# A change to a kernel

A Trainium2 kernel in raw Bass. Each change is traced through the code before it is run; then its result is given, and at the end why.

## The inputs

From the reference program:

~~~python
kernel_name = 'mk_gnn_resnorm_d4_gnn_r64_f388a5'
~~~

The reference program's inputs, by name, type and shape:

~~~text
x: float32 [50000, 256]
src: int32 [12500]
dst: int32 [12500]
edge_attr_64: float32 [12500, 64]
L0_gnn_W1: float32 [256, 8, 32]
L0_gnn_a_src1: float32 [8, 32]
L0_gnn_a_dst1: float32 [8, 32]
L0_gnn_b1: float32 [256]
L0_gnn_W2: float32 [256, 1, 256]
L0_gnn_a_src2: float32 [1, 256]
L0_gnn_a_dst2: float32 [1, 256]
L0_gnn_b2: float32 [256]
L1_gnn_Wq: float32 [256, 256]
L1_gnn_bq: float32 [256]
L1_gnn_Wk: float32 [256, 256]
L1_gnn_bk: float32 [256]
L1_gnn_Wv: float32 [256, 256]
L1_gnn_bv: float32 [256]
L2_gnn_W1: float32 [320, 256]
L2_gnn_b1: float32 [256]
L2_gnn_W2: float32 [256, 256]
L2_gnn_b2: float32 [256]
L2_gnn_Wg: float32 [320, 256]
L2_gnn_bg: float32 [256]
L2_gnn_gamma: float32 [256]
L2_gnn_beta: float32 [256]
L3_gnn_W_in: float32 [256, 256]
L3_gnn_b_in: float32 [256]
L3_gnn_W_out: float32 [256, 256]
L3_gnn_b_out: float32 [256]
~~~

## The kernel

This version passes the check below. Parts that the changes do not touch are left out, as marked.

~~~python
import itertools
from contextlib import ExitStack, contextmanager
import numpy as np
import concourse.bass as bass
from concourse import mybir
P = 128
F32 = mybir.dt.float32
I32 = mybir.dt.int32
ALU = mybir.AluOpType
ACT = mybir.ActivationFunctionType
AXX = mybir.AxisListType.X
BIG = 1e30
EPS = 1e-5
OFF_TABLE = 65536.0
STEPS = 6
class Stage:
# ... lines 17 to 23 left out
    def sb(self, name, shape, dt=F32, n=None):
        if n is None:
            return self.ctx.enter_context(self.nc.sbuf_tensor(self.tag + name, shape, dt))
        return [self.ctx.enter_context(self.nc.sbuf_tensor(f"{self.tag}{name}{i}", shape, dt)) for i in range(n)]
    def ps(self, name, n):
        return [self.ctx.enter_context(self.nc.psum_tensor(f"{self.tag}{name}{i}", [P, 512], F32)) for i in range(n)]
    def sem(self, name, n=None):
        got = [self.nc.alloc_semaphore(self.tag + (name if n is None else f"{name}{i}")) for i in range(n or 1)]
        self.sems += got
        return got[0] if n is None else got
# ... lines 34 to 43 left out
    def __init__(self, eng, sem, per=None, turn=0):
        self.eng, self.sem, self.per = eng, sem, per
# ... lines 46 to 53 left out
def heads(ap, h):
    return ap.rearrange("p (h j) -> p h j", h=h)
# ... lines 56 to 62 left out
        self.N, self.D = a["x"].shape
        self.T = T = a["key_rows"].shape[0]
        self.R = R = T * P
        self.early = 36
        self.H, self.DE = 8, a["edge_attr_t"].shape[0]
        D, H = self.D, self.H
# ... lines 69 to 80 left out
        self.ends = dram("ends", [T, 2, D])
        sb = lambda name, shape, dt=F32: ctx.enter_context(nc.sbuf_tensor(name, shape, dt))
# ... lines 83 to 95 left out
        self.ident = sb("ident", [P, P])
# ... lines 97 to 100 left out
        self.upper = sb("upper", [T, T])
# ... lines 102 to 108 left out
        self.real = sb("real", [P, 1])
        sb = lambda name, shape, dt=F32: edge_ctx.enter_context(nc.sbuf_tensor(name, shape, dt))
# ... lines 111 to 140 left out
    def __init__(self, net, st, H, banks=4):
        T = net.T
        self.net, self.T = net, T
# ... lines 144 to 146 left out
        self.ends = st.sb("seg_ends", [T, 2, H])
# ... lines 148 to 150 left out
        self.bank = st.ps("seg_bank", banks)
# ... lines 152 to 155 left out
        T, net, nc, bank = self.T, self.net, self.net.nc, self.bank
# ... lines 157 to 181 left out
        T, net, nc, m = self.T, self.net, self.net.nc, n * P
        V = nc.vector
# ... lines 184 to 195 left out
        T, net, nc, m = self.T, self.net, self.net.nc, n * P
        V = nc.vector
# ... lines 198 to 208 left out
        T, net, nc, m = self.T, self.net, self.net.nc, n * P
        V = nc.vector
# ... lines 211 to 224 left out
        T, net, nc, m = self.T, self.net, self.net.nc, n * P
        V = nc.vector
# ... lines 227 to 243 left out
def setup(net):
    nc, a, T, D, H, C, N, R = net.nc, net.a, net.T, net.D, net.H, net.C, net.N, net.R
    with Stage(nc) as st:
# ... lines 247 to 272 left out
        chain = st.sem("dve_chain")
# ... lines 274 to 280 left out
        bank = st.ps("setup_bank", 4)
# ... lines 282 to 350 left out
        def _(act):
# ... lines 352 to 355 left out
            for m in range(C):
                mv = nc.scalar.activation(w1t[:, m, :], bank[m][:, 0:D], ACT.Copy)
            mv.then_inc(w1t_ready, 1)
            act.wait_ge(transposed, 2)
            for c in range(C):
                mv = nc.scalar.activation(net.w12[:, c, :], bank[2 + c][:, 0:D], ACT.Copy)
# ... lines 362 to 486 left out
def ln_stats(net, dve, chain, j, S, ready, parts, var, slots=None):
    V = net.nc.vector
# ... lines 489 to 511 left out
    return net.nc.scalar.activation(out, x, ACT.Identity, bias=s[:, 12 + i:13 + i], scale=s[:, 20 + i:21 + i])
# ... lines 513 to 529 left out
class Unmet:
    G, POWERS, POWERED = 2, 4, 8
    def __init__(self, net, ctx, tag, units):
        nc = net.nc
        self.net, self.nc, self.D, self.C, self.N, self.tag, self.ctx = net, nc, net.D, net.C, net.N, tag, ctx
        self.rows = self.G * P
        self.units = units
        G, C, D = self.G, net.C, net.D
# ... lines 538 to 542 left out
        self.S = self.sb("small", [P, 48], 2)
# ... lines 544 to 550 left out
    def sb(self, name, shape, n=None):
        if n is None:
            return self.ctx.enter_context(self.nc.sbuf_tensor(f"{self.tag}_{name}", shape, F32))
        return [self.ctx.enter_context(self.nc.sbuf_tensor(f"{self.tag}_{name}{i}", shape, F32)) for i in range(n)]
    def sem(self, name):
        return self.nc.alloc_semaphore(f"{self.tag}_{name}")
# ... lines 557 to 560 left out
    def past(eng, sem, value):
        if not isinstance(value, int) or value > 0:
            eng.wait_ge(sem, value)
# ... lines 564 to 575 left out
    def scales(self, act, j, u):
        act.wait_ge(self.scaled, j * 2 + (u + 1))
        for g in range(self.G):
            sc = self.nc.scalar.activation(self.Z[u][:, g, :], self.net.bc["gamma"][:], ACT.Identity, bias=self.S[u][:, self.POWERED + g:self.POWERED + g + 1],
                                           scale=self.S[u][:, self.POWERED + 2 + g:self.POWERED + g + 3])
# ... lines 581 to 586 left out
        V, s = self.nc.vector, self.S[u]
# ... lines 588 to 591 left out
        V = self.nc.vector
        ch = Chain(dve, self.z_chain, 6, j * 2 + u)
# ... lines 594 to 602 left out
        V, s = self.nc.vector, self.S[u]
# ... lines 604 to 626 left out
class Dense(Unmet):
# ... lines 628 to 635 left out
        G, C, D = self.G, net.C, net.D
# ... lines 637 to 639 left out
        self.V = self.sb("powers", [P, 16], 2)
        self.powered = self.sem("powered")
        self.xt_in = [self.sem(f"xt_loaded{u}") for u in range(2)]
        self.stored = [self.sem(f"stored{u}") for u in range(2)]
# ... lines 644 to 687 left out
    def silu(self, act, j, u):
        act.wait_ge(self.hidden_made, j * 2 + (u + 1))
        self.past(act, self.out_made, j * 2 + u)
        for m in range(self.C):
            mv = self.nc.scalar.activation(self.HT[:, m, :], self.hd[:, 2 * m * P:2 * (m + 1) * P], ACT.Silu, bias=self.net.cols[:, 1, m:m + 1])
# ... lines 693 to 698 left out
    def scales(self, act, j, u):
        v, i = self.powers_of(j, u, self.FIRST)
        act.wait_ge(self.powered, i)
        for g in range(self.G):
            sc = self.nc.scalar.activation(self.Z[u][:, g, :], self.net.bc["gamma"][:], ACT.Identity, bias=v[:, 8 + g:9 + g],
                                           scale=v[:, 10 + g:11 + g])
# ... lines 705 to 716 left out
        V = self.nc.vector
# ... lines 718 to 723 left out
        V, s = self.nc.vector, self.S[u]
# ... lines 725 to 729 left out
        V, s = self.nc.vector, self.S[u]
# ... lines 731 to 828 left out
class Sources(Unmet):
    POWERS, POWERED = 6, 44
    def __init__(self, net, ctx):
        super().__init__(net, ctx, "s", net.T // 2)
        G, D = self.G, net.D
        self.X1 = self.sb("x1_rows", [P, G, D], 2)
        self.X2 = self.sb("x2_rows", [P, G, D], 2)
        self.H = self.sb("h_rows", [P, G, D], 2)
# ... lines 837 to 854 left out
        net, D = self.net, self.D
# ... lines 856 to 862 left out
    def x_rows(self, act, j, u):
# ... lines 864 to 866 left out
        for g in range(self.G):
            self.nc.scalar.activation(self.X1[u][:, g, :], self.U[u][:, g, :], ACT.Copy, scale=self.S[u][:, 42 + g:43 + g])
            mv = self.nc.scalar.activation(self.X2[u][:, g, :], self.U[u][:, g, :], ACT.Copy, scale=self.S[u][:, 44 + g:45 + g])
# ... lines 870 to 880 left out
        V, s = self.nc.vector, self.S[u]
# ... lines 882 to 885 left out
def project1(net):
    nc, a, D, C, T, H, R = net.nc, net.a, net.D, net.C, net.T, net.H, net.R
    NX, NH, AHEAD = 6, 4, 4
    with Stage(nc) as st:
        src = Sources(net, st.ctx)
        X = st.sb("a_x", [P, 2, D], n=NX)
# ... lines 892 to 895 left out
        EQ = st.sb("a_equal", [P, P], n=NH)
# ... lines 897 to 905 left out
        past = src.past
# ... lines 907 to 1064 left out
def softmax(net, layer):
    nc, T, H = net.nc, net.T, net.H
# ... lines 1067 to 1069 left out
    with Stage(nc) as st:
        wide = max(n, 2)
        L = st.sb("sm_logits", [T, wide * P])
        S = st.sb("sm_own", [T, wide * P])
        W = st.sb("sm_work", [T, wide * P])
        seg = Segments(net, st, wide)
        bank = st.ps("sm_bank", 4)
        rows_ready, rows_moved, exp_ask, exp_done, w_ready, cols_ready, chain = (st.sem(f"sm_{x}") for x in (
# ... lines 1078 to 1168 left out
class Search:
    TILES, NB = 4, 2
    def __init__(self, net, st):
        T, W = net.T, self.TILES
        self.net, self.nc, self.st = net, net.nc, st
# ... lines 1174 to 1177 left out
        self.before = st.sb("k_before", [T, P + 1])
# ... lines 1179 to 1187 left out
        self.keys_in, self.cleared, self.chain, self.steps_ready, self.reached, self.spread, self.counted, self.rows_chain = (
            st.sem(f"k_{n}") for n in ("keys_loaded", "cleared", "chain", "steps_ready", "reached", "spread", "counted", "rows_chain"))
    def load(self, sp):
        T = self.net.T
# ... lines 1192 to 1197 left out
        V, ch = self.nc.vector, Chain(dve, self.chain)
# ... lines 1199 to 1218 left out
        V, ch = self.nc.vector, Chain(dve, self.rows_chain)
        row, net = self.net.src_rep, self.net
# ... lines 1221 to 1247 left out
    def count(self, act, g):
        if g < self.groups:
# ... lines 1250 to 1253 left out
            for k in range(W):
                t = g * W + k
                for i in range(2):
                    ct = self.nc.scalar.activation(self.junk[g % self.NB][:, 2 * k + i, 0:P - 1], bank[:, k * P + 1:(k + 1) * P], ACT.Sign, bias=self.node[:, 1 + i, t:t + 1],
                                                   scale=-1.0, accum_out=self.signs[:, i, t:t + 1])
            ct.then_inc(self.counted, 1)
def gat1(net):
    nc, D, T, R, H = net.nc, net.D, net.T, net.R, net.H
    G, NB = 2, 4
    N = T // G
    with Stage(nc) as st:
        EQ = st.sb("b_equal", [P, G, P], n=NB)
        X = st.sb("b_x", [P, G, 2, D], n=NB)
        M = st.sb("b_messages", [P, G, 2, D], n=2)
        O = st.sb("b_out", [P, G, D], n=3)
        EF = st.sb("b_ends", [T, 2, D])
        prod = st.sb("b_products", [P, 2, H, T])
        find = Search(net, st)
        eq_in, x_in = (st.sem(f"b_{n}", NB) for n in ("eq_loaded", "x_loaded"))
        ends_out, stored = (st.sem(f"b_{n}", m) for n, m in (("ends_stored", 3), ("out1_stored", 3)))
        ends_in, scattered, msg_ready, summed, o_ready, dots_chain = (st.sem(f"b_{n}") for n in (
            "ends_loaded", "scattered", "messages_ready", "summed", "out1_ready", "dots_chain"))
        sums = st.ps("b_sums", 2)
        past = Unmet.past
        two = lambda bank: bank[:, :].rearrange("p (g d) -> p g d", g=G)
# ... lines 1279 to 1331 left out
        def _(dve):
# ... lines 1333 to 1343 left out
            def join(k):
                if 0 <= k <= N:
                    dve.wait_ge(summed, k + 1)
                    past(dve, stored[k % 3], 16 * (k // 3))
                    past(dve, ends_out[k % 3], 16 * (k // 3))
                    if k == N:
                        V.tensor_tensor(O[k % 3][0:T, 0, :], sums[k % 2][0:T, 0:D], EF[:, 1, :], ALU.add).then_inc(o_ready, 1)
                    else:
                        V.tensor_tensor(O[k % 3][:], two(sums[k % 2]), M[k % 2][:, :, 1, :], ALU.add).then_inc(o_ready, 1)
# ... lines 1353 to 1370 left out
class Softmax2:
    def __init__(self, net, st):
        T = net.T
        self.net, self.nc = net, net.nc
        self.L = st.sb("sm_logits", [T, P])
        self.S = st.sb("sm_own", [T, P])
# ... lines 1377 to 1379 left out
        self.bank = st.ps("sm_bank", 2)
        self.rows_ready, self.rows_moved, self.exp_ask, self.exp_done, self.w_ready, self.cols_ready, self.chain = (st.sem(f"sm_{x}") for x in (
            "rows_ready", "rows_moved", "exp_ask", "exp_done", "weights_ready", "cols_ready", "dve_chain"))
    def rows(self, pe, dots_ready, value):
        pe.wait_ge(dots_ready, value)
        T = self.net.T
        for k in range(5):
            mm = self.nc.tensor.transpose(self.bank[k // 4][0:T, k % 4 * P:(k % 4 + 1) * P], self.net.dots2[:, k, :], self.net.ident[:])
        mm.then_inc(self.rows_ready, 1)
    def cols(self, pe):
        T = self.net.T
# ... lines 1391 to 1395 left out
        T = self.net.T
# ... lines 1397 to 1407 left out
        self.ch = Chain(dve, self.chain)
# ... lines 1409 to 1411 left out
        V, ch, L, S, W, dots, T = self.nc.vector, self.ch, self.L, self.S, self.W, self.dots, self.net.T
# ... lines 1413 to 1425 left out
        V, ch, L, S, W = self.nc.vector, self.ch, self.L, self.S, self.W
# ... lines 1427 to 1439 left out
        V, ch, L, S, W = self.nc.vector, self.ch, self.L, self.S, self.W
# ... lines 1441 to 1455 left out
    nc, D, T = net.nc, net.D, net.T
# ... lines 1457 to 1469 left out
        past = Unmet.past
# ... lines 1471 to 1539 left out
def gat2(net):
    nc, a, D, C, T, R = net.nc, net.a, net.D, net.C, net.T, net.R
    G, NB = 2, 3
    N = T // G
    with Stage(nc) as st:
        EQ = st.sb("d_equal", [P, G, P], n=NB)
        O = st.sb("d_out1", [P, G, D], n=NB)
        X = st.sb("d_x", [P, G, D], n=NB)
        A = st.sb("d_agg", [P, G, D], n=2)
        XT = st.sb("d_xt", [P, C, G * P], n=2)
        Y = st.sb("d_y", [P, G, D], n=3)
        S = st.sb("d_small", [P, 32], n=4)
        EF = st.sb("d_ends", [T, 2, D])
        eq_in, o_in, x_in = (st.sem(f"d_{n}", NB) for n in ("eq_loaded", "out1_loaded", "x_gathered"))
        ends_out, stored = (st.sem(f"d_{n}", m) for n, m in (("ends_stored", 2), ("x1_stored", 3)))
        (ends_in, scattered, cleared, weighted_ready, summed, agg_ready, b_ready, tp_made, xt_ready, projected, y_ready, chain, var, dev, shift, x1_ready) = (
            st.sem(f"d_{n}") for n in ("ends_loaded", "scattered", "x_cleared", "weighted", "summed", "agg_ready", "x_biased", "transposed", "xt_ready",
                                       "projected", "y_ready", "dve_chain", "var_ready", "dev_ready", "shift_ready", "x1_ready"))
        sums, tps, prs = (st.ps(f"d_ps_{n}", 2) for n in ("sums", "t", "p"))
        TURNS = N + 5
        past = Unmet.past
        tiles = lambda tab, k: tab[k * G * P:(k + 1) * G * P, :].rearrange("(g p) d -> p g d", p=P)
        two = lambda bank: bank[:, :].rearrange("p (g d) -> p g d", g=G)
        def rows(k):
            return (P, G) if k < N else (T, 1)
        block = st.ctx.enter_context(nc.Block())
        @block.sync
        def _(sp):
            def load(k):
                if k < N:
                    past(sp, summed, k - NB + 1)
                    sp.dma_start(EQ[k % NB][:], net.eq_tab[k * G:(k + 1) * G, :, :].rearrange("g p e -> p g e")).then_inc(eq_in[k % NB], 16)
                    past(sp, agg_ready, k - NB + 1)
                    sp.dma_start(O[k % NB][:], tiles(net.out1, k)).then_inc(o_in[k % NB], 16)
            def store_ends(k):
                if 0 <= k < N:
                    sp.wait_ge(agg_ready, k + 1)
                    sp.dma_start(net.ends[k * G:(k + 1) * G, :, :].rearrange("g r d -> r g d"), A[k % 2][0:2, :, :]).then_inc(ends_out[k % 2], 16)
            def store(k):
                if 0 <= k < N:
                    sp.wait_ge(x1_ready, k + 1)
                    sp.dma_start(tiles(net.x1, k), Y[k % 3][:]).then_inc(stored[k % 3], 16)
            for k in range(2):
                load(k)
            for i in range(TURNS):
                load(i + 2)
                store_ends(i - 1)
                if i == N:
                    for u in range(2):
                        sp.wait_ge(ends_out[u], 16 * (N // 2))
                    sp.dma_start(EF[:], net.ends[:, :, :]).then_inc(ends_in, 16)
                store(i - 4)
        @block.gpsimd
        def _(gp):
            def get(k):
                if k <= N:
                    past(gp, y_ready, k - NB + 1)
                if k < N:
                    for g in range(G):
                        t = k * G + g
                        gather(net, X[k % NB][:, g, :], a["x"], net.index[:, t, 1:2]).then_inc(x_in[k % NB], 16)
                if k == N:
                    nc.gpsimd.memset(X[k % NB][0:T, 0, :], 0.0).then_inc(cleared, 1)
                    gp.wait_ge(cleared, 1)
                    nc.gpsimd.indirect_dma_start(X[k % NB][0:T, 0, :], None, a["x"], bass.IndirectOffsetOnAxis(net.bound_node[:, 0:1], 0),
                                                 bounds_check=net.N - 1, oob_is_err=False).then_inc(x_in[k % NB], 16)
            def power(k):
                if 0 <= k <= N:
                    p, w = rows(k)
                    s = S[k % 4]
                    gp.wait_ge(var, k + 1)
                    nc.gpsimd.tensor_tensor(s[0:p, 20:20 + w], s[0:p, 16:16 + w], net.neg_half[0:p, 0:w], ALU.pow).then_inc(dev, 1)
                    gp.wait_ge(dev, k + 1)
                    nc.gpsimd.tensor_tensor(s[0:p, 22:22 + w], s[0:p, 18:18 + w], s[0:p, 20:20 + w], ALU.mult).then_inc(shift, 1)
# ... lines 1614 to 1619 left out
            for u in range(3):
                gp.wait_ge(stored[u], 16 * len(range(u, N, 3)))
            for k, index in enumerate((net.bound_row, net.first_row)):
                nc.gpsimd.indirect_dma_start(net.x1, bass.IndirectOffsetOnAxis(index[:, 0:1], 0), Y[N % 3][0:T, 0, :], None,
                                             bounds_check=2 * R - 1, oob_is_err=False).then_inc(scattered, 16)
                gp.wait_ge(scattered, 16 * (k + 1))
        @block.tensor
        def _(pe):
            def total(k):
                if k <= N:
                    past(pe, agg_ready, k - 1)
                    if k == N:
                        pe.wait_ge(ends_in, 16)
                        nc.tensor.matmul(sums[k % 2][0:T, 0:D], net.upper[:], EF[:, 0, :], start=True, stop=True).then_inc(summed, 1)
                    else:
                        pe.wait_ge(weighted_ready, k + 1)
                        for g in range(G):
                            mm = nc.tensor.matmul(sums[k % 2][:, g * D:(g + 1) * D], EQ[k % NB][:, g, :], net.out1_src[:, k * G + g, :], start=True, stop=True)
                        mm.then_inc(summed, 1)
            def transposes(k):
                if 0 <= k <= N:
                    p, w = rows(k)
                    pe.wait_ge(agg_ready, k + 1)
                    past(pe, xt_ready, k - 1)
                    for c in range(C):
                        for g in range(w):
                            mm = nc.tensor.transpose(tps[k % 2][:, (c * G + g) * P:(c * G + g) * P + p], A[k % 2][0:p, g, c * P:(c + 1) * P], net.ident[0:p, 0:p])
                    mm.then_inc(tp_made, 1)
            def project(k):
                if 0 <= k <= N:
                    p, w = rows(k)
                    pe.wait_ge(xt_ready, k + 1)
                    past(pe, y_ready, k - 1)
# ... lines 1653 to 1661 left out
        def _(act):
            def move(k):
                if 0 <= k <= N:
# ... lines 1665 to 1668 left out
                    nc.scalar.activation(XT[k % 2][:, :, 0:e], bank[:, :, 0:e], ACT.Copy).then_inc(xt_ready, 1)
            def norm(k):
                if 0 <= k <= N:
                    p, w = rows(k)
                    act.wait_ge(shift, k + 1)
                    for g in range(w):
                        mv = nc.scalar.activation(Y[k % 3][0:p, g, :], Y[k % 3][0:p, g, :], ACT.Identity, bias=S[k % 4][0:p, 22 + g:23 + g],
                                                  scale=S[k % 4][0:p, 20 + g:21 + g])
                    mv.then_inc(x1_ready, 1)
            for i in range(TURNS):
                move(i - 1)
                norm(i - 4)
        @block.vector
        def _(dve):
            V = nc.vector
            def weigh(k):
                if k < N:
                    dve.wait_ge(eq_in[k % NB], 16 * (k // NB + 1))
                    for g in range(G):
                        t = k * G + g
                        wt = V.tensor_scalar(EQ[k % NB][:, g, :], EQ[k % NB][:, g, :], net.scores[:, 0, t:t + 1], None, ALU.mult)
                    wt.then_inc(weighted_ready, 1)
            def aggregate(k):
                if 0 <= k <= N:
                    dve.wait_ge(summed, k + 1)
                    past(dve, tp_made, k - 1)
                    past(dve, ends_out[k % 2], 16 * (k // 2))
                    if k == N:
                        V.tensor_tensor(A[k % 2][0:T, 0, :], sums[k % 2][0:T, 0:D], EF[:, 1, :], ALU.add).then_inc(agg_ready, 1)
                    else:
                        dve.wait_ge(o_in[k % NB], 16 * (k // NB + 1))
                        for g in range(G):
                            t = k * G + g
                            ag = V.scalar_tensor_tensor(A[k % 2][:, g, :], O[k % NB][:, g, :], net.scores[:, 1, t:t + 1], sums[k % 2][:, g * D:(g + 1) * D],
                                                        ALU.mult, ALU.add)
                        ag.then_inc(agg_ready, 1)
            def bias(k):
                if 0 <= k <= N:
                    p, w = rows(k)
                    dve.wait_ge(x_in[k % NB], 32 * (k // NB + 1) if k < N else 32 * (N // NB) + 16)
                    V.tensor_tensor(X[k % NB][0:p, 0:w, :], X[k % NB][0:p, 0:w, :], net.c12[0:p, :].unsqueeze(1).broadcast_to([p, w, D]),
                                    ALU.add).then_inc(b_ready, 1)
            def join(k):
                if 0 <= k <= N:
                    p, w = rows(k)
                    s, y = S[k % 4], Y[k % 3]
                    ch = Chain(dve, chain, 2 * w + 1, 0)
                    ch.base = k * (2 * G + 1)
                    dve.wait_ge(projected, k + 1)
                    dve.wait_ge(b_ready, k + 1)
                    past(dve, stored[k % 3], 16 * (k // 3))
                    V.tensor_tensor(y[0:p, 0:w, :], two(prs[k % 2])[0:p, 0:w, :], X[k % NB][0:p, 0:w, :], ALU.add).then_inc(y_ready, 1)
                    dve.wait_ge(y_ready, k + 1)
                    past(dve, x1_ready, k - 3)
                    for g in range(w):
                        ch(V.bn_stats(s[0:p, 6 * g:6 * g + 6], y[0:p, g, :]))
                    ch.wait()
                    for g in range(w):
                        ch(V.bn_aggr(s[0:p, 12 + 2 * g:14 + 2 * g], s[0:p, 6 * g:6 * g + 6]))
                    ch.wait()
                    ch(V.tensor_scalar(s[0:p, 18:18 + w], s[0:p, 12:12 + 2 * w:2], -1.0, None, ALU.mult))
                    V.tensor_scalar(s[0:p, 16:16 + w], s[0:p, 13:13 + 2 * w:2][:, 0:w], EPS, None, ALU.add).then_inc(var, 1)
                    ch.close()
            for i in range(TURNS):
                weigh(i)
                aggregate(i - 1)
                bias(i - 2)
                join(i - 3)
def project_qkv(net):
    nc, D, C, T, H = net.nc, net.D, net.C, net.T, net.H
    NX, AHEAD = 6, 4
    with Stage(nc) as st:
        X = st.sb("e_x", [P, 2, D], n=NX)
# ... lines 1742 to 1745 left out
        bias = st.sb("e_bias", [P, 3, D])
# ... lines 1747 to 1749 left out
        tps, qvs, kps = (st.ps(f"e_ps_{n}", 2) for n in ("t", "qv", "k"))
        past = Unmet.past
        block = st.ctx.enter_context(nc.Block())
        @block.sync
        def _(sp):
            for k, name in enumerate(("bq", "bv", "bk")):
                sp.dma_start(bias[:, k, :], net.a[name].partition_broadcast(P)).then_inc(bias_in, 16)
        @block.gpsimd
        def _(gp):
            for t in range(T):
                past(gp, tp_made, t - NX + 1)
                gather(net, X[t % NX][:, 0, :], net.x1, net.table_row[:, t:t + 1]).then_inc(got[t % NX], 16)
                gather(net, X[t % NX][:, 1, :], net.x1, net.dst_row[:, t:t + 1]).then_inc(got[t % NX], 16)
        @block.tensor
        def _(pe):
            def transposes(t):
                if t < T:
                    pe.wait_ge(got[t % NX], 32 * (t // NX + 1))
                    past(pe, xt_ready, t - 1)
                    for k in range(4):
                        mm = nc.tensor.transpose(tps[t % 2][:, k * P:(k + 1) * P], X[t % NX][:, k // 2, (k % 2) * P:(k % 2 + 1) * P], net.ident[:])
# ... lines 1771 to 1786 left out
                project(i - 1)
        @block.scalar
        def _(act):
            for t in range(T):
                act.wait_ge(tp_made, t + 1)
                past(act, keyed, t - 1)
                nc.scalar.activation(XT[t % 2][:].rearrange("p k e -> p (k e)"), tps[t % 2][:, :], ACT.Copy).then_inc(xt_ready, 1)
        @block.vector
        def _(dve):
            V = nc.vector
            def biased(t):
                if t < T:
                    b = t % 2
                    dve.wait_ge(queried, t + 1)
                    past(dve, qk_ready, t - 1)
                    V.tensor_tensor(Q[b][:], qvs[b][:, 0:D], bias[:, 0, :], ALU.add).then_inc(q_ready, 1)
                    V.tensor_tensor(net.v_edge[:, t, :], qvs[b][:, D:2 * D], bias[:, 1, :], ALU.add).then_inc(v_ready, 1)
                    dve.wait_ge(keyed, t + 1)
                    V.tensor_tensor(K[b][:], kps[b][:, 0:D], bias[:, 2, :], ALU.add).then_inc(k_ready, 1)
            def score(t):
                if 0 <= t < T:
                    b = t % 2
                    dve.wait_ge(qk_ready, t + 1)
                    V.tensor_reduce(net.scores[:, 0:H, t], heads(QK[b][:], H), AXX, ALU.add).then_inc(scored, 1)
            def product(t):
                if 0 <= t < T:
                    b = t % 2
                    dve.wait_ge(q_ready, t + 1)
                    dve.wait_ge(k_ready, t + 1)
                    past(dve, scored, t - 1)
                    V.tensor_tensor(QK[b][:], Q[b][:], K[b][:], ALU.mult).then_inc(qk_ready, 1)
            dve.wait_ge(bias_in, 48)
            for i in range(T + 2):
                biased(i)
                score(i - 2)
                product(i - 1)
def attend(net):
    nc, D, T, R, H = net.nc, net.D, net.T, net.R, net.H
    G, NB = 2, 4
    N = T // G
# ... lines 1827 to 1841 stand in the diff
        two = lambda bank: bank[:, :].rearrange("p (g d) -> p g d", g=G)
        def rows(k):
            return (P, G) if k < N else (T, 1)
        block = st.ctx.enter_context(nc.Block())
        @block.sync
        def _(sp):
            def load(k):
# ... lines 1849 to 1860 stand in the diff
                    sp.dma_start(tiles(net.x2, k), Y[k % 4][:]).then_inc(stored[k % 4], 16)
            for k in range(3):
                load(k)
            for i in range(TURNS):
                load(i + 3)
                store_ends(i - 1)
                if i == N:
                    for u in range(2):
                        sp.wait_ge(ends_out[u], 16 * (N // 2))
                    sp.dma_start(EF[:], net.ends[:, :, :]).then_inc(ends_in, 16)
                store(i - 2)
        @block.gpsimd
# ... lines 1873 to 1879 stand in the diff
                nc.gpsimd.tensor_tensor(s[0:p, 22:22 + w], s[0:p, 18:18 + w], s[0:p, 20:20 + w], ALU.mult).then_inc(shift, 1)
            gp.wait_ge(x2_ready, N + 1)
            for u in range(4):
                gp.wait_ge(stored[u], 16 * len(range(u, N, 4)))
            for k, index in enumerate((net.bound_row, net.first_row)):
                nc.gpsimd.indirect_dma_start(net.x2, bass.IndirectOffsetOnAxis(index[:, 0:1], 0), Y[N % 4][0:T, 0, :], None,
                                             bounds_check=R - 1, oob_is_err=False).then_inc(scattered, 16)
# ... lines 1887 to 1942 stand in the diff
                    ch.wait()
# ... lines 1944 to 1952 stand in the diff
    N = T // G
    with Stage(nc) as st:
        X = st.sb("g_x", [P, G, D], n=NB)
        A = st.sb("g_attr", [DE + 1, G * P], n=NB)
        EQ = st.sb("g_equal", [P, G, P], n=NB)
        X2 = st.sb("g_x2", [P, G, D], n=NB)
        XT = st.sb("g_xt", [P, C, G * P], n=2)
        RL = st.sb("g_relu", [P, C, G * P])
        TH = st.sb("g_tanh", [P, G, D])
        CB = st.sb("g_core", [P, G, D])
        M = st.sb("g_messages", [P, G, D], n=2)
        Y = st.sb("g_y", [P, G, D], n=2)
        B = st.sb("g_x2_biased", [P, G, D], n=2)
        Z = st.sb("g_z", [P, G, D], n=2)
        X3 = st.sb("g_x3", [P, G, D], n=2)
        X3T = st.sb("g_x3t", [P, C, G * P])
        HB = st.sb("g_hidden", [P, G, D])
        H_first = st.sb("g_h_first", [T, 1, D])
        S = st.sb("g_small", [P, 48], n=2)
        EF = st.sb("g_ends", [T, 2, D])
        bias = st.sb("g_bias", [P, 2, D])
        got, attr_in, eq_in, x2_in = (st.sem(f"g_{n}", NB) for n in ("gathered", "attr_loaded", "eq_loaded", "x2_loaded"))
        ends_out, x3_out, h_out = (st.sem(f"g_{n}", 2) for n in ("ends_stored", "x3_stored", "h_stored"))
        (x2_first, centred, bias_in, bias_ready, ones_ready, ends_in, scattered, first_out, first_in, tp_made, xt_ready, hid_made, relu_ready, gate_made, tanh_ready, core_made,
         core_biased, msg_ready, summed, y_ready, chain1, var1, dev1, b_ready, z_ready, chain2, var2, dev2, shift2, x3_ready, x3t_made, x3t_ready,
         rows_made, rows_biased, h_ready) = (st.sem(f"g_{n}") for n in (
            "x2_first_loaded", "centred", "bias_loaded", "bias_ready", "ones_ready", "ends_loaded", "scattered", "h_first_stored", "acc_first_loaded", "transposed", "xt_ready", "hidden_made", "relu_ready",
            "gate_made", "tanh_ready", "core_made", "core_biased", "messages_ready", "summed", "y_ready", "chain1", "var1", "dev1", "x2_biased",
            "z_ready", "chain2", "var2", "dev2", "shift2", "x3_ready", "x3t_made", "x3t_ready", "rows_made", "rows_biased", "h_ready"))
        tps, hds, gts, crs, sums, t3s, hhs = st.ps("g_bank", 7)
        TURNS = N + 5
        past = Unmet.past
        def rows(k):
            return (P, G) if k < N else (T, 1)
        tiles = lambda tab, k: tab[k * G * P:(k + 1) * G * P, :].rearrange("(g p) d -> p g d", p=P)
        x3_rows = net.x3.rearrange("t p d -> (t p) d")
        two = lambda bank: bank[:, :].rearrange("p (g d) -> p g d", g=G)
        block = st.ctx.enter_context(nc.Block())
        @block.sync
        def _(sp):
            def load(k):
                if k < N:
                    past(sp, gate_made, k - NB + 1)
                    sp.dma_start(A[k % NB][0:DE, :], a["edge_attr_t"][:, k * G * P:(k + 1) * G * P]).then_inc(attr_in[k % NB], 16)
                    past(sp, summed, k - NB + 1)
                    sp.dma_start(EQ[k % NB][:], net.eq_tab[k * G:(k + 1) * G, :, :].rearrange("g p e -> p g e")).then_inc(eq_in[k % NB], 16)
                    past(sp, b_ready, k - NB + 1)
                    past(sp, y_ready, k - NB + 1)
                    sp.dma_start(X2[k % NB][:], tiles(net.x2, k)).then_inc(x2_in[k % NB], 16)
                if k == N:
                    sp.wait_ge(b_ready, N - NB + 1)
                    sp.wait_ge(y_ready, N - NB + 1)
                    sp.dma_start(X2[N % NB][0:T, 0, :], net.x2[0:R, :].rearrange("(t p) d -> t p d", p=P)[:, 1, :]).then_inc(x2_first, 16)
            def store_ends(k):
                if 0 <= k < N:
                    sp.wait_ge(y_ready, k + 1)
                    sp.dma_start(net.ends[k * G:(k + 1) * G, :, :].rearrange("g r d -> r g d"), Y[k % 2][0:2, :, :]).then_inc(ends_out[k % 2], 16)
# ... lines 2010 to 2017 left out
            for i, name in enumerate(("bm2", "b_in")):
                sp.dma_start(bias[:, i, :], a[name].partition_broadcast(P)).then_inc(bias_in, 16)
            for k in range(2):
                load(k)
            for i in range(TURNS):
# ... lines 2023 to 2026 left out
                if i == N:
                    for u in range(2):
                        sp.wait_ge(ends_out[u], 16 * (N // 2))
                    sp.dma_start(EF[:], net.ends[:, :, :]).then_inc(ends_in, 16)
# ... lines 2031 to 2039 left out
        def _(gp):
            def get(k):
                if k < N:
                    past(gp, tp_made, k - NB + 1)
                    for g in range(G):
                        gather(net, X[k % NB][:, g, :], net.x2, net.table_row[:, k * G + g:k * G + g + 1]).then_inc(got[k % NB], 16)
            def pow_1(k):
                if 0 <= k <= N:
                    p, w = rows(k)
# ... lines 2049 to 2051 left out
            def pow_2(k):
                if 0 <= k <= N:
                    p, w = rows(k)
# ... lines 2055 to 2059 left out
            def put(tab, index, buf):
                nc.gpsimd.indirect_dma_start(tab, bass.IndirectOffsetOnAxis(index[:, 0:1], 0), buf[0:T, 0, :], None,
                                             bounds_check=R - 1, oob_is_err=False).then_inc(scattered, 16)
# ... lines 2063 to 2078 left out
            gp.wait_ge(scattered, 32)
        @block.tensor
        def _(pe):
            def transposes(k):
                if k < N:
                    pe.wait_ge(got[k % NB], 32 * (k // NB + 1))
                    past(pe, xt_ready, k)
                    for c in range(C):
                        for g in range(G):
                            mm = nc.tensor.transpose(tps[:, (c * G + g) * P:(c * G + g + 1) * P], X[k % NB][:, g, c * P:(c + 1) * P], net.ident[:])
# ... lines 2089 to 2122 left out
            def total(k):
                if 0 <= k <= N:
                    past(pe, y_ready, k)
                    if k == N:
                        pe.wait_ge(ends_in, 16)
                        nc.tensor.matmul(sums[0:T, 0:D], net.upper[:], EF[:, 0, :], start=True, stop=True).then_inc(summed, 1)
                    else:
                        pe.wait_ge(eq_in[k % NB], 16 * (k // NB + 1))
                        pe.wait_ge(msg_ready, k + 1)
                        for g in range(G):
                            mm = nc.tensor.matmul(sums[:, g * D:(g + 1) * D], EQ[k % NB][:, g, :], M[k % 2][:, g, :], start=True, stop=True)
                        mm.then_inc(summed, 1)
            def transposes_3(k):
                if 0 <= k <= N:
                    p, w = rows(k)
# ... lines 2138 to 2162 left out
        def _(act):
            def silu(k):
                if 0 <= k <= N:
                    p, w = rows(k)
                    act.wait_ge(rows_biased, k + 1)
                    real = net.real if k < N else net.ones
                    out = net.acc[:, k * G:(k + 1) * G, :] if k < N else H_first[:]
                    nc.scalar.activation(out, HB[0:p, 0:w, :], ACT.Silu, scale=real[0:p, 0:1]).then_inc(h_ready, 1)
            def move_x(k):
                if k < N:
                    act.wait_ge(tp_made, k + 1)
                    past(act, gate_made, k - 1)
                    nc.scalar.activation(XT[k % 2][:].rearrange("p c e -> p (c e)"), tps[:, :], ACT.Copy).then_inc(xt_ready, 1)
            def move_x3(k):
                if 0 <= k <= N:
# ... lines 2178 to 2182 left out
                    nc.scalar.activation(X3T[:, :, 0:e], bank[:, :, 0:e], ACT.Copy).then_inc(x3t_ready, 1)
# ... lines 2184 to 2188 left out
            def tanh(k):
                if k < N:
                    act.wait_ge(gate_made, k + 1)
                    past(act, msg_ready, k)
                    nc.scalar.activation(TH[:].rearrange("p g d -> p (g d)"), gts[:, :], ACT.Tanh, scale=0.5).then_inc(tanh_ready, 1)
            def norm(k):
                if 0 <= k <= N:
                    p, w = rows(k)
                    act.wait_ge(shift2, k + 1)
                    past(act, x3_out[k % 2], 16 * (k // 2))
                    past(act, x3t_made, k - 1)
                    for g in range(w):
                        mv = nc.scalar.activation(X3[k % 2][0:p, g, :], Z[k % 2][0:p, g, :], ACT.Identity, bias=S[k % 2][0:p, 42 + g:43 + g],
                                                  scale=S[k % 2][0:p, 40 + g:41 + g])
                    mv.then_inc(x3_ready, 1)
# ... lines 2204 to 2212 left out
        def _(dve):
            V = nc.vector
            def bias_rows(k):
                if 0 <= k <= N:
# ... lines 2217 to 2219 left out
                    V.tensor_tensor(HB[0:p, 0:w, :], two(hhs)[0:p, 0:w, :], bias[0:p, 1:2, :].broadcast_to([p, w, D]), ALU.add).then_inc(rows_biased, 1)
# ... lines 2221 to 2249 left out
            def join(k):
                if 0 <= k <= N:
                    p, w = rows(k)
                    s, y, z = S[k % 2], Y[k % 2], Z[k % 2]
                    ch = Chain(dve, chain1, 2 * w, 0)
                    ch.base = k * 2 * G
                    dve.wait_ge(summed, k + 1)
                    past(dve, ends_out[k % 2], 16 * (k // 2))
                    if k == N:
                        V.tensor_tensor(y[0:p, 0, :], sums[0:p, 0:D], EF[:, 1, :], ALU.add).then_inc(y_ready, 1)
                    else:
                        dve.wait_ge(x2_in[k % NB], 16 * (k // NB + 1))
                        V.scalar_tensor_tensor(y[:], X2[k % NB][:], net.real[:, 0:1], two(sums), ALU.mult, ALU.add).then_inc(y_ready, 1)
                    dve.wait_ge(y_ready, k + 1)
                    for g in range(w):
                        ch(V.bn_stats(s[0:p, 6 * g:6 * g + 6], y[0:p, g, :]))
                    ch.wait()
                    for g in range(w):
                        ch(V.bn_aggr(s[0:p, 12 + 2 * g:14 + 2 * g], s[0:p, 6 * g:6 * g + 6]))
                    ch.wait()
                    V.tensor_scalar(s[0:p, 16:16 + w], s[0:p, 13:13 + 2 * w:2][:, 0:w], EPS, None, ALU.add).then_inc(var1, 1)
                    past(dve, x3_ready, k - 1)
                    for g in range(w):
                        zed = V.scalar_tensor_tensor(z[0:p, g, :], y[0:p, g, :], s[0:p, 12 + 2 * g:13 + 2 * g], net.bc["gamma"][0:p, :], ALU.subtract, ALU.mult)
                    zed.then_inc(centred, 1)
                    ch.close()
            def message(k):
                if k < N:
                    dve.wait_ge(core_made, k + 1)
                    V.tensor_tensor(CB[:], two(crs), bias[:, 0:1, :].broadcast_to([P, G, D]), ALU.add).then_inc(core_biased, 1)
                    dve.wait_ge(core_biased, k + 1)
                    dve.wait_ge(tanh_ready, k + 1)
                    past(dve, summed, k - 1)
                    V.scalar_tensor_tensor(M[k % 2][:], TH[:], 1.0, CB[:], ALU.add, ALU.mult).then_inc(msg_ready, 1)
# ... lines 2284 to 2302 left out
def diffuse(net):
    nc, D, T, R = net.nc, net.D, net.T, net.R
# ... lines 2305 to 2307 left out
    NM, NY, AHEAD = 10, 10, 8
    with Stage(nc) as st:
# ... lines 2310 to 2312 left out
        M = st.sb("i_messages", [P, D], n=NM)
        EQ = st.sb("i_equal", [P, P], n=NM)
        Y = st.sb("i_y", [P, D], n=NY)
        EF = st.sb("i_ends", [T, 2, D])
        B = st.sb("i_bound", [T, D])
        scale = st.sb("i_scale", [P, STEPS, T])
        got, eq_in, stored = st.sem("i_gathered", NM), st.sem("i_eq_loaded", NM), st.sem("i_stored", NY)
        scale_ready, summed, added, ends_in, scattered = (
# ... lines 2321 to 2441 left out
def output(net, tab):
    nc, a, D, C, T, N = net.nc, net.a, net.D, net.C, net.T, net.N
    G, NB, NY = 2, 4, 8
    U = T // G
    with Stage(nc) as st:
        A = st.sb("j_a", [P, G, D], n=NB)
        X = st.sb("j_x", [P, G, D], n=NB)
        XT = st.sb("j_xt", [P, C, G * P], n=2)
        Y = st.sb("j_y", [P, G, D], n=NY)
        junk = st.sb("j_junk", [P, 2 * G, D])
        S = st.sb("j_small", [P, 6 * G], n=2)
        a_in, x_in = (st.sem(f"j_{n}", NB) for n in ("acc_loaded", "x_loaded"))
        written = st.sem("j_written", NY)
        b_ready, tp_made, xt_ready, projected, y_ready, squared, var, dev, o_ready = (st.sem(f"j_{n}") for n in (
# ... lines 2456 to 2459 left out
        past = Unmet.past
        two = lambda bank: bank[:, :].rearrange("p (g d) -> p g d", g=G)
# ... lines 2462 to 2514 left out
        def _(act):
# ... lines 2516 to 2528 left out
            def norm(k):
                if 0 <= k < U:
                    act.wait_ge(dev, k // 2 + 1)
                    for g in range(G):
                        at = (4 + k % 2) * G + g
                        nm = nc.scalar.activation(Y[k % NY][:, g, :], Y[k % NY][:, g, :], ACT.Copy, scale=S[k // 2 % 2][:, at:at + 1])
                    nm.then_inc(o_ready, 1)
# ... lines 2536 to 2540 left out
        def _(dve):
            V = nc.vector
            def bias(k):
# ... lines 2544 to 2546 left out
            def join(k):
                if 0 <= k < U:
                    dve.wait_ge(projected, k + 1)
                    dve.wait_ge(b_ready, k + 1)
                    past(dve, written[k % NY], 16 * G * (k // NY))
                    V.tensor_tensor(Y[k % NY][:], two(prs[k % 2]), X[k % NB][:], ALU.add).then_inc(y_ready, 1)
# ... lines 2553 to 2583 left out
def layouts(x, src, dst, edge_attr):
    N, E = x.shape[0], src.shape[0]
    T = -(-E // (P - 1))
# ... lines 2587 to 2590 left out
    before = np.concatenate([np.full((1, 1), -1, dst.dtype), key[:-1, -1:]])
# ... lines 2592 to 2606 left out
    D = i["x"].shape[1]
# ... lines 2608 to 2631 left out
~~~

## The check

Each version is built for the chip and then run in the instruction-level simulator with its race detector on. The run must end, and the outputs must be finite and agree with the reference within bounds. A version can fail by a data race, a semaphore race, a deadlock, NaN or inf, wrong values, a read of memory that it has not written, or a refusal by the build. The simulator fills memory that was never written with NaN and refuses most reads of bytes that still belong to an earlier tile.

## Change 1, to the kernel above

~~~diff
--- before.py
+++ after.py
@@ -1827,15 +1827,17 @@
     with Stage(nc) as st:
         EQ = st.sb("f_equal", [P, G, P], n=NB)
         X = st.sb("f_x", [P, G, D], n=NB)
-        M = st.sb("f_messages", [P, G, D], n=2)
+        M = st.sb("f_messages", [P, G, D], n=3)
         Y = st.sb("f_y", [P, G, D], n=4)
-        S = st.sb("f_small", [P, 32], n=2)
+        S = st.sb("f_small", [P, 32], n=4)
+        E = st.sb("f_end_rows", [2, G, D], n=2)
+        keep = st.sb("f_keep", [P, P])
         EF = st.sb("f_ends", [T, 2, D])
         eq_in, x_in = (st.sem(f"f_{n}", NB) for n in ("eq_loaded", "x_loaded"))
         ends_out, stored = (st.sem(f"f_{n}", m) for n, m in (("ends_stored", 2), ("x2_stored", 4)))
-        ends_in, scattered, msg_ready, summed, y_ready, chain, var, dev, shift, x2_ready = (st.sem(f"f_{n}") for n in (
-            "ends_loaded", "scattered", "messages_ready", "summed", "y_ready", "dve_chain", "var_ready", "dev_ready", "shift_ready", "x2_ready"))
-        sums = st.ps("f_sums", 2)
+        ends_in, scattered, msg_ready, summed, kept, e_ready, chain, var, dev, shift, x2_ready = (st.sem(f"f_{n}") for n in (
+            "ends_loaded", "scattered", "messages_ready", "summed", "kept", "end_rows_ready", "dve_chain", "var_ready", "dev_ready", "shift_ready", "x2_ready"))
+        sums = st.ps("f_sums", 4)
         TURNS = N + 3
         past = Unmet.past
         tiles = lambda tab, k: tab[k * G * P:(k + 1) * G * P, :].rearrange("(g p) d -> p g d", p=P)
@@ -1849,12 +1851,11 @@
                 if k < N:
                     past(sp, summed, k - NB + 1)
                     sp.dma_start(EQ[k % NB][:], net.eq_tab[k * G:(k + 1) * G, :, :].rearrange("g p e -> p g e")).then_inc(eq_in[k % NB], 16)
-                    past(sp, y_ready, k - NB + 1)
                     sp.dma_start(X[k % NB][:], tiles(net.x1, k)).then_inc(x_in[k % NB], 16)
             def store_ends(k):
                 if 0 <= k < N:
-                    sp.wait_ge(y_ready, k + 1)
-                    sp.dma_start(net.ends[k * G:(k + 1) * G, :, :].rearrange("g r d -> r g d"), Y[k % 4][0:2, :, :]).then_inc(ends_out[k % 2], 16)
+                    sp.wait_ge(e_ready, k + 1)
+                    sp.dma_start(net.ends[k * G:(k + 1) * G, :, :].rearrange("g r d -> r g d"), E[k % 2][:]).then_inc(ends_out[k % 2], 16)
             def store(k):
                 if 0 <= k < N:
                     sp.wait_ge(x2_ready, k + 1)
@@ -1873,7 +1874,7 @@
         def _(gp):
             for k in range(N + 1):
                 p, w = rows(k)
-                s = S[k % 2]
+                s = S[k % 4]
                 gp.wait_ge(var, k + 1)
                 nc.gpsimd.tensor_tensor(s[0:p, 20:20 + w], s[0:p, 16:16 + w], net.neg_half[0:p, 0:w], ALU.pow).then_inc(dev, 1)
                 gp.wait_ge(dev, k + 1)
@@ -1887,56 +1888,64 @@
                 gp.wait_ge(scattered, 16 * (k + 1))
         @block.tensor
         def _(pe):
+            pe.wait_ge(kept, 1)
             for k in range(N + 1):
-                past(pe, y_ready, k - 1)
+                past(pe, x2_ready, k - 3)
+                bank = sums[k % 4]
                 if k == N:
                     pe.wait_ge(ends_in, 16)
-                    nc.tensor.matmul(sums[k % 2][0:T, 0:D], net.upper[:], EF[:, 0, :], start=True, stop=True).then_inc(summed, 1)
+                    nc.tensor.matmul(bank[0:T, 0:D], net.upper[:], EF[:, 0, :], start=True, stop=False)
+                    nc.tensor.matmul(bank[0:T, 0:D], net.ident[0:T, 0:T], EF[:, 1, :], start=False, stop=True).then_inc(summed, 1)
                 else:
+                    pe.wait_ge(x_in[k % NB], 16 * (k // NB + 1))
                     pe.wait_ge(eq_in[k % NB], 16 * (k // NB + 1))
-                    pe.wait_ge(msg_ready, k + 1)
                     for g in range(G):
-                        mm = nc.tensor.matmul(sums[k % 2][:, g * D:(g + 1) * D], EQ[k % NB][:, g, :], M[k % 2][:, g, :], start=True, stop=True)
+                        out = bank[:, g * D:(g + 1) * D]
+                        nc.tensor.matmul(out, keep[:], X[k % NB][:, g, :], start=True, stop=False)
+                        if g == 0:
+                            pe.wait_ge(msg_ready, k + 1)
+                        mm = nc.tensor.matmul(out, EQ[k % NB][:, g, :], M[k % 3][:, g, :], start=False, stop=True)
                     mm.then_inc(summed, 1)
         @block.scalar
         def _(act):
-            for k in range(N + 1):
-                p, w = rows(k)
-                act.wait_ge(shift, k + 1)
+            def ends(k):
                 if k < N:
-                    act.wait_ge(ends_out[k % 2], 16 * (k // 2 + 1))
-                for g in range(w):
-                    mv = nc.scalar.activation(Y[k % 4][0:p, g, :], Y[k % 4][0:p, g, :], ACT.Identity, bias=S[k % 2][0:p, 22 + g:23 + g],
-                                              scale=S[k % 2][0:p, 20 + g:21 + g])
-                mv.then_inc(x2_ready, 1)
+                    act.wait_ge(summed, k + 1)
+                    past(act, ends_out[k % 2], 16 * (k // 2))
+                    nc.scalar.activation(E[k % 2][:], two(sums[k % 4])[0:2], ACT.Copy).then_inc(e_ready, 1)
+            def norm(k):
+                if 0 <= k <= N:
+                    p, w = rows(k)
+                    act.wait_ge(shift, k + 1)
+                    past(act, stored[k % 4], 16 * (k // 4))
+                    for g in range(w):
+                        mv = nc.scalar.activation(Y[k % 4][0:p, g, :], sums[k % 4][0:p, g * D:(g + 1) * D], ACT.Identity,
+                                                  bias=S[k % 4][0:p, 22 + g:23 + g], scale=S[k % 4][0:p, 20 + g:21 + g])
+                    mv.then_inc(x2_ready, 1)
+            for i in range(N + 3):
+                ends(i)
+                norm(i - 2)
         @block.vector
         def _(dve):
             V = nc.vector
             def message(k):
                 if k < N:
-                    past(dve, summed, k - 1)
+                    past(dve, summed, k - 2)
                     for g in range(G):
                         t = k * G + g
-                        ms = V.tensor_tensor(heads(M[k % 2][:, g, :], H), heads(net.v_edge[:, t, :], H),
+                        ms = V.tensor_tensor(heads(M[k % 3][:, g, :], H), heads(net.v_edge[:, t, :], H),
                                              net.scores[:, 0:H, t:t + 1].broadcast_to([P, H, D // H]), ALU.mult)
                     ms.then_inc(msg_ready, 1)
-            def join(k):
+            def stats(k):
                 if 0 <= k <= N:
                     p, w = rows(k)
-                    s, y = S[k % 2], Y[k % 4]
+                    s = S[k % 4]
                     ch = Chain(dve, chain, 2 * w + 1, 0)
                     ch.base = k * (2 * G + 1)
                     dve.wait_ge(summed, k + 1)
-                    past(dve, stored[k % 4], 16 * (k // 4))
-                    past(dve, x2_ready, k - 1)
-                    if k == N:
-                        V.tensor_tensor(y[0:p, 0, :], sums[k % 2][0:p, 0:D], EF[:, 1, :], ALU.add).then_inc(y_ready, 1)
-                    else:
-                        dve.wait_ge(x_in[k % NB], 16 * (k // NB + 1))
-                        V.scalar_tensor_tensor(y[:], X[k % NB][:], net.real[:, 0:1], two(sums[k % 2]), ALU.mult, ALU.add).then_inc(y_ready, 1)
-                    dve.wait_ge(y_ready, k + 1)
+                    past(dve, x2_ready, k - 3)
                     for g in range(w):
-                        ch(V.bn_stats(s[0:p, 6 * g:6 * g + 6], y[0:p, g, :]))
+                        ch(V.bn_stats(s[0:p, 6 * g:6 * g + 6], sums[k % 4][0:p, g * D:(g + 1) * D]))
                     ch.wait()
                     for g in range(w):
                         ch(V.bn_aggr(s[0:p, 12 + 2 * g:14 + 2 * g], s[0:p, 6 * g:6 * g + 6]))
@@ -1944,9 +1953,11 @@
                     ch(V.tensor_scalar(s[0:p, 18:18 + w], s[0:p, 12:12 + 2 * w:2], -1.0, None, ALU.mult))
                     V.tensor_scalar(s[0:p, 16:16 + w], s[0:p, 13:13 + 2 * w:2][:, 0:w], EPS, None, ALU.add).then_inc(var, 1)
                     ch.close()
+            V.tensor_scalar(keep[:], net.ident[:], net.real[:, 0:1], None, ALU.mult).then_inc(kept, 1)
+            message(0)
             for i in range(N + 2):
-                message(i)
-                join(i - 1)
+                message(i + 1)
+                stats(i - 1)
 def mlp(net):
     nc, a, D, C, T, R, DE = net.nc, net.a, net.D, net.C, net.T, net.R, net.DE
     G, NB = 2, 3
~~~

### Trace

1. Inventory, hunk by hunk.
 - Allocation: `M` 2→3 slots, `S` 2→4, new `E` [2,G,D]×2, new `keep` [P,P], `sums` 2→4 PSUM banks. Semaphore `y_ready` goes; `kept` and `e_ready` come.
 - `load`: the `y_ready` wait before the `X` load goes.
 - `store_ends`: source becomes `E[k % 2]`, gated by `e_ready`.
 - gpsimd: `S[k % 4]`.
 - tensor: waits `kept`, then `x2_ready` at k-3; `keep`×`X` and `EQ`×`M` accumulate in `sums[k % 4]`; the last trip accumulates `upper` and `ident` products.
 - scalar: `ends(k)` copies rows 0:2 to `E`; `norm(k)` reads PSUM and writes `Y[k % 4]`.
 - vector: `message` uses `M[k % 3]`; `join` becomes `stats`, reading PSUM directly.
 - vector loop: `keep` is built, `message(0)` is hoisted, then `message(i + 1)` and `stats(i - 1)`.

2. Space. `M` grows 2 KiB, `S` 256 B, `E` 4 KiB and `keep` 512 B per partition. The full total cannot be formed from the printed lines. The stage's own buffers come to about 33 KiB, near `gat2`'s 31.5 KiB. Four banks of eight are used. Growth is small.

3. Is `keep` equivalent to the removed scaling? `V.tensor_scalar(keep[:], net.ident[:], net.real[:, 0:1], None, ALU.mult)` gives diag(real), its own transpose, so `keep.T @ X` is real·X by row. A NaN in one row of `X` would now spread through the contraction. However, the old `scalar_tensor_tensor` also multiplied every row of `X` by `real` and would have carried that NaN into `y`. `gat2` stores all N·G·P rows of `x1` after normalisation. No new NaN source appears. `kept` precedes the first matmul.

4. Accumulation flags. D=256, as two halves of D fill 512 columns. For g=0: start at columns 0:256, then accumulate and stop. Only then does g=1 start at 256:512. The Trainium skill's PSUM page says a first-matmul flag clears written bits over the whole bank in the written quadrants. Clearing g=0's bits after that group ended loses no data. At k=N both matmuls address 0:T, 0:D, the first starting and the second accumulating; `ident[0:T, 0:T]` adds `EF[:, 1, :]`, the term that `join` added. `ends_in` covers both halves of `EF`.

5. Removed waits on `X`. PE is now its only reader. Load k=4 waits `past(sp, summed, k - NB + 1)`, which is 1, after the last matmul of k=0. That wait stands before the `EQ` load on the same queue, so it also covers the `X` load. PE waits `x_in[k % NB]` at 16·(k//4+1): 16 for k=0, 32 for k=4. The load that could raise it further needs this trip's `summed`. The reuse is ordered.

6. `M`. `message(3)` writes slot 0 and waits `summed` ≥ 1, after k=0's read. At k=10 the wait is 8, covering trip 7 in the same slot. PE waits `msg_ready` k+1 before g=0's second matmul, and g=1 comes later on that queue.

7. PSUM reuse. At k=4 PE waits `x2_ready` ≥ 1. `norm(0)` reads bank 0 after `shift`, hence after `stats(0)`, so the wait covers the DVE reads. `ends(0)` precedes `norm(0)` on ACT. Is its read finished by then? The page calls ScalarE's queue strict FIFO, though issue order alone is not completion. Here SP's `store_ends(0)` waits `e_ready`, and it precedes `store(0)` and turn 1's `load(4)`, whose `x_in` PE waits at k=4. `load(k)` sits at SP turn k-3, after `store_ends(k-5)`, whose semaphore proves `ends(k-5)` but not `ends(k-4)`. That leaves `ends(k-4)` to ACT order: it comes two turns before `norm(k-4)`, with waits and activations between, and the same last-of-several increment covers earlier activations of `norm`. A completion inversion is not supported by the FIFO description.

8. `S`. `stats(4)` rewrites slot 0 after `past(dve, x2_ready, k - 3)`, value 1, so `norm(0)` has consumed scale and bias. The gpsimd writes follow `var`. The chain count is 2w+1=5 for w=2 and base k·5; the last trip has 3 from base 5N. The steps inside `stats` still issue exactly 2w+1 chained operations.

9. `E` and `Y`. `ends(2)` waits `ends_out[0]` ≥ 16, after store 0; store 2 needs `e_ready` ≥ 3. Shapes [2,G,D] match `"g r d -> r g d"`. `norm(4)` waits `stored[0]` ≥ 16. At k=N, N//4 counts every earlier store in slot N%4, and the scatters wait `x2_ready` ≥ N+1. Only rows 0:T are written and read there.

10. Deadlock, first trips. DVE makes `keep`, message 0, message 1; PE runs k=0; ACT does `ends(0)`; DVE turn 1 makes message 2, then `stats(0)`. ACT `norm(0)` at turn 2 follows `ends(2)`, needing PE k=2, whose message is already made and whose `x2_ready` threshold is negative.
 Middle: PE k=i needs `norm(i-4)`, done at ACT turn i-2, before `ends(i)`. DVE `message(i)` at turn i-1 waits only `summed` i-2. SP's turn i waits `summed` i and `e_ready` i, then `x2_ready` i-1; the last needs PE trip i, loaded at turn i-3.
 Last: `ends(N-1)` needs PE N-1; SP stores its rows and loads `EF` before `store(N-2)`; PE N needs that `EF` and `norm(N-4)`. `stats(N)` runs at DVE turn N+1 and `norm(N)` at ACT turn N+2. No cycle is found.

11. Same-bank access by two engines. `ends(k)` and `stats(k)` both wait `summed` k+1 and both read `sums[k % 4]`, partitions 0:2 overlapping. Nothing orders these reads. The PSUM page says even ScalarE-read with VectorE-read in one bank and quadrant collides on the chip and can return wrong data. As bytes, the pair has no write, so it is not a memory-order hazard; as a bank access it is a genuine hardware risk. Whether the check's detector counts two reads is not stated. `norm(k)` is ordered after `stats(k)` by `shift`, and the three trips on either side use other banks.

12. Operand legality: `bn_stats` reads one fp32 PSUM input of 256 elements; ACT reads PSUM and writes SBUF; the matmul operands are in SBUF. All are allowed.

13. Forecast. Arithmetic, slots and progress all close. The riskiest access is the unordered read pair of step 11, and no line closes it as a bank conflict. Its bytes are unchanged by either party, and PE's rewrite is held by `past(pe, x2_ready, k - 3)`. A detector built on conflicting reads and writes should accept it; one that models read-read bank collisions would report a conflict. The former is held somewhat likelier, so a pass is forecast with that reservation.

Verdict before the run: it passes the check (chance of passing: 62 in 100).

### Result

The version failed with a data race.

~~~text
PsumBankConflict: PSUM bank conflict (core 0): Activation READ(s9_f_sums0) and the earlier DVE READ(s9_f_sums0) both use PSUM bank 0, partitions 0-31, and nothing orders them: the earlier instruction is DVE instruction #3297 and engine Activation is only synchronized with DVE instructions through #3291.
Prior Instruction I-22344 : DVE BNStats out=[dt.float32@s9_f_small0_set+6:[[32, 128], [1, 6]]] in=[dt.float32@s9_f_sums0_set+256:[[512, 128], [1, 256]]]  update:S[s9_f_dve_chain]++1
Current Instruction I-21987 : ACT Activation wait:S[s9_f_summed]>=1 out=[dt.float32@s9_f_end_rows0_set:[[512, 2], [1, 512]]] in=[dt.float32@s9_f_sums0_set:[[512, 2], [1, 512]], 0, 1, 0] func=ActivationFunctionType.Copy  update:S[s9_f_end_rows_ready]++1
~~~

## Trying a fix

Step 11 found this fault: the Activation read waiting `summed` >= 1 is `ends(0)`, and the DVE BNStats at `sums0` offset 256 is the g=1 read in `stats(0)`. `ends(k)` must wait for `var` at k+1, incremented after both statistics reads.

~~~diff
--- before.py
+++ after.py
@@ -1913,4 +1913,5 @@
                     act.wait_ge(summed, k + 1)
                     past(act, ends_out[k % 2], 16 * (k // 2))
+                    act.wait_ge(var, k + 1)
                     nc.scalar.activation(E[k % 2][:], two(sums[k % 4])[0:2], ACT.Copy).then_inc(e_ready, 1)
             def norm(k):
~~~

The `var` increment follows the chained `bn_stats` reads, so the ACT copy comes after them, while `norm(k)` already follows through `shift`. The new risk is a cycle: `ends(k)` now needs `stats(k)`, which needs `summed` k+1 and `norm(k-4)`; `message(k+2)` ahead of it needs `summed` k+1. ACT has issued `norm(k-4)` two turns earlier, so progress remains. No space or count changes; a hidden second fault is the remaining doubt. Chance of passing: 88 in 100.

The patched version passed the check.

The run confirms that the `var` wait orders the two readers and that the simulated run ends without a deadlock; the patched version was not run on a chip. It cures the fault and gives up the overlap of the `E` copy with `stats(k)`. The forecast's "`message(k+2)` ahead of it needs `summed` k+1" is off by one: `past(dve, summed, k - 2)` makes it `summed` k.

## Why change 1 failed

The rule that decides the case is on the Trainium skill's PSUM page: accesses by two engines to one bank and 32-partition quadrant must be ordered, reads against reads included, even on disjoint columns. The old kernel kept to it because only `join`, on VectorE, read `sums`, while ScalarE read `Y`. A chip is exposed too: the page measured `PSUM_COLLISION` and mostly wrong reader data when two such streams overlap. How often they would overlap here is not known.

The trace in hindsight. Step 11 found the exact pair and the shared wait, and cited the collision rule. It then stopped at "Whether the check's detector counts two reads is not stated", and step 13 held it likelier that the detector was one "built on conflicting reads and writes", which would accept the pair. The version is built for the chip and run with a race detector, and the page counts ScalarE-read with VectorE-read as a collision. That was reason enough to forecast a failure by a race.

Step 7 is also wrong in saying that `store_ends(0)` precedes turn 1's `load(4)`. SP's turn 1 issues `load(i + 3)`, which is `load(4)`, before `store_ends(i - 1)`, which is `store_ends(0)`. The step's later general formula, `store_ends(k-5)` before `load(k)`, is the right one. The step also misses a chain of waits where it leaves `ends(k-4)` to ACT order. On ScalarE, `norm(k-4)` comes after the waits of `ends(k-2)`, and the wait there on `ends_out` needs the end-row store of trip k-4, which itself waited for `e_ready` of that trip. So `ends(k-4)` has completed before `norm(k-4)` is issued, and `past(pe, x2_ready, k - 3)` then orders the bank's reuse after both reads by semaphores.

To carry over. When a change makes ScalarE and VectorE both read a PSUM bank after the same matmul increment, look for a wait that orders one reader after the other.
